# A change to a kernel

A Trainium2 kernel in raw Bass. Each change is traced through the code before it is run; then its result is given, and at the end why.

## The kernel

This version passes the check below. Parts that the changes do not touch are left out, as marked.

~~~python
from contextlib import ExitStack
from dataclasses import dataclass
from typing import Any
import numpy as np
import concourse.bass as bass
from concourse import mybir
P = 128
F32 = mybir.dt.float32
F32R = mybir.dt.float32r
I32 = mybir.dt.int32
ALU = mybir.AluOpType
ACT = mybir.ActivationFunctionType
B, S, E, H = 4, 1024, 512, 16
D = E // H
TOK = B * S
ET = E // P
HPG = P // D
CH = 512
NCH = TOK // CH
TT = CH // P
EPS = 1e-5
BASE_COUPLING = 0.1
INV_SQRT_D = float(np.float32(1.0) / np.sqrt(np.float32(D)))
QB = 256
# ... lines 25 to 28 left out
SB_FIRST, SB_END = 16512, 229344
SB_AM = SB_FIRST + 512
SB_V0 = SB_AM + 32768
SB_K0 = SB_V0 + 4096
SB_Q0 = SB_K0 + 16384
SB_Q1 = SB_Q0 + 4096
# ... lines 35 to 40 stand in the diff
        return
# ... lines 42 to 46 left out
class Placer:
    def __init__(self, nc, offset, end):
        self.nc, self.offset, self.end = nc, offset, end
    def __call__(self, name, shape, dt=F32):
        size = 4 * int(np.prod(shape[1:]))
        at, self.offset = self.offset, self.offset + (size + 31) // 32 * 32
        assert self.offset <= self.end, (name, self.offset, self.end)
        return self.nc.alloc_sbuf_tensor_at(name, shape, dt, offset=at)
@dataclass
class Weighted:
# ... lines 57 to 60 left out
    o_all: Any
    rinv_all: Any
    parts: Any
    o_stored: Any
    rinv_stored: Any
# ... lines 66 to 71 stand in the diff
    sp.wait_ge(w.step, 5 * n)
# ... lines 73 to 75 left out
    at = b * S + half * CH
# ... lines 77 to 93 left out
def store_weighted(sp, w, n):
# ... lines 95 to 98 left out
    for part, tile in enumerate((w.hi, w.lo)):
        sp.dma_start(w.parts[part, g * P:(g + 1) * P, at:at + CH], tile[:]).then_inc(w.stored, 16)
def make_identity(pool, ident, filled, ready):
    pool.memset(ident[:], 0.0).then_inc(filled, 1)
    pool.wait_ge(filled, 1)
    pool.affine_select(out=ident[:], in_=ident[:], compare_op=ALU.not_equal, fill=1.0,
                       base=0, pattern=[[-1, P]], channel_multiplier=1).then_inc(ready, 1)
def three_pass(pe, acc, w_hi, w_lo, r_hi, r_lo, first, last):
# ... lines 107 to 115 stand in the diff
        w_hi = sb("p_w_hi", [P, 3, ET, E], F32R)
        w_lo = sb("p_w_lo", [P, 3, ET, E], F32R)
        x_raw = sb("p_x_raw", [P, TT, E])
        c_raw = sb("p_c_raw", [P, ET, CH])
        c_hi = sb("p_c_hi", [P, ET, CH], F32R)
        c_lo = sb("p_c_lo", [P, ET, CH], F32R)
        xn = sb("p_xn", [P, TT, E])
        xT_hi = sb("p_xT_hi", [P, ET, CH], F32R)
        xT_lo = sb("p_xT_lo", [P, ET, CH], F32R)
        out_hi = sb("p_out_hi", [P, ET, CH], F32R)
        out_lo = sb("p_out_lo", [P, ET, CH], F32R)
        v_out = sb("p_v_out", [P, TT, E])
        bv_rows = sb("p_bv_rows", [P, E])
        bias_q = sb("p_bias_q", [P, ET])
        bias_k = sb("p_bias_k", [P, ET])
        stats = sb("p_stats", [P, TT, 6])
        mv = sb("p_mv", [P, TT, 2])
        var_eps = sb("p_var_eps", [P, TT])
        rstd = sb("p_rstd", [P, TT])
        minus_half = sb("p_minus_half", [P, TT])
        acc = ctx.enter_context(nc.psum_tensor("p_acc", [P, 4, CH], F32))
# ... lines 137 to 142 stand in the diff
        wk_tile_loaded = [sem(f"p_wk_tile_loaded{t}") for t in range(ET)]
# ... lines 144 to 151 left out
        mv_ready = sem("p_mv_ready")
        var_ready = sem("p_var_ready")
        rstd_ready = sem("p_rstd_ready")
# ... lines 155 to 218 left out
        def _(sp):
            for t in range(ET):
                sp.dma_start(c_raw[:, t, :], ctxT[0, t * P:(t + 1) * P, :]).then_inc(c_tile_loaded[t], 16)
            with nc.allow_non_contiguous_dma(reason="a bias of one element per partition"):
# ... lines 223 to 228 stand in the diff
                        return parts[part, m * P:(m + 1) * P, ds(c * CH, CH)]
                    sp.wait_ge(hi_ready, 2 * ET * c + h0 + m + 1)
                    sp.dma_start(tile(0), out_hi[:, m, :].bitcast(F32)).then_inc(stored[m], 16)
                    sp.wait_ge(acc_read, NACC * c + n0 + m + 1 + 4)
                    sp.dma_start(tile(1), out_lo[:, m, :].bitcast(F32)).then_inc(stored[m], 16)
# ... lines 234 to 278 left out
        def _(act):
# ... lines 280 to 297 left out
            def high_parts(c, n0, bias):
                for m in range(4):
                    wait(act, stored[m], 64 * c + (32 if n0 else 0))
                    act.wait_ge(acc_ready, NACC * c + n0 + m + 1)
                    act.activation(out_hi[:, m, :], acc[:, (n0 + m) % 4, :], ACT.Identity,
                                   bias=bias[:, m:m + 1]).then_inc(hi_ready, 1)
# ... lines 304 to 310 left out
                high_parts(c, 8, bias_q)
# ... lines 312 to 317 stand in the diff
            dve.sem_inc(acc_read, 4)
# ... lines 319 to 359 left out
            def chunk(c, more):
# ... lines 361 to 365 left out
                for m in range(4):
                    dve.wait_ge(acc_ready, NACC * c + 4 + m + 1)
                    dve.tensor_tensor(v_out[:, m, :], acc[:, m, :], bv_rows[:], ALU.add).then_inc(acc_read, 1)
# ... lines 369 to 373 left out
            chunk(0, True)
# ... lines 375 to 381 stand in the diff
    UG = UB * NQB
# ... lines 383 to 394 left out
    with ExitStack() as ctx:
        def sem(name):
            return ctx.enter_context(nc.semaphore(name))
        q_st1 = Placer(nc, SB_Q1, SB_WO)("a_q_st1", [P, HPG, QB], F32R)
        masks = Placer(nc, SB_WO, SB_ST)
        m_raw = masks("a_m_raw", [P, 2, S], I32)
        adj_raw = masks("a_adj_raw", [P, 2, S])
# ... lines 402 to 408 stand in the diff
        neg = sb("a_neg", [P, 2, S])
        prob = sb("a_prob", [P, NPROB, S])
# ... lines 411 to 417 stand in the diff
        rinvT = sb("a_rinvT", [UG, P])
        sc_ps = ctx.enter_context(nc.psum_tensor("a_sc_ps", [P, 2, S], F32))
# ... lines 420 to 423 left out
        v_loaded = [sem(f"a_v_loaded{n}") for n in range(2)]
# ... lines 425 to 431 stand in the diff
# ... lines 432 to 474 left out
        def _(sp):
# ... lines 476 to 483 stand in the diff
                sp.wait_ge(v_stored, 32 * (b + 1))
                sp.dma_start(v_sb[g % 2][:], v_all[b * S:(b + 1) * S, g * P:(g + 1) * P].rearrange("(t p) f -> p t f", p=P)
                             ).then_inc(v_loaded[g % 2], 16)
            def store_o(n):
                b, g, qb = n // BPB, n // NQB % GPB, n % NQB
                sp.wait_ge(o_ready, n + 2)
                sp.dma_start(weighted.o_all[g * P:(g + 1) * P, b * S + qb * QB:b * S + (qb + 1) * QB], o_sb[:, n % 2]).then_inc(o_stored[n % 2], 16)
# ... lines 491 to 507 left out
            def load_wo():
                sp.wait_ge(weighted.stored, 32 * WO_BEHIND)
                sp.dma_start(wo_raw[:], WoT.rearrange("(t p) f -> p t f", p=P)).then_inc(wo_loaded, 16)
            load_x(0)
            for t in range(NG * NQB):
# ... lines 513 to 515 left out
                if qb == 1 and G + 1 < NG:
# ... lines 517 to 522 stand in the diff
                if t + 2 in X_SLOTS:
                    store_x(X_SLOTS.index(t + 2))
                if weighted_at(t + 2) is not None:
                    store_weighted(sp, weighted, weighted_at(t + 2))
# ... lines 527 to 542 left out
        def _(pool):
# ... lines 544 to 559 left out
            def minus_infinity(b, t):
                pool.wait_ge(m_loaded[t % 2], 16 * (KT // 2 * (b - 1) + t // 2 + 1))
                pool.tensor_scalar(m_raw[:, t % 2, :].bitcast(F32), m_raw[:, t % 2, :], 0.0, -BIG,
                                   ALU.is_equal, ALU.mult).then_inc(big_ready, 1)
            def add_adj(b, t):
# ... lines 565 to 568 left out
# ... lines 569 to 577 stand in the diff
                pool.tensor_scalar(wo_t[:], wo_raw[:], SPLITTER, 0.0, ALU.mult, ALU.add).then_inc(wo_step, 1)
# ... lines 579 to 581 left out
                pool.tensor_tensor(wo_hi[:], wo_t[:], wo_d[:], ALU.subtract).then_inc(wo_step, 1)
                pool.wait_ge(wo_step, 3)
                pool.tensor_tensor(wo_lo[:], wo_raw[:], wo_hi[:].bitcast(F32), ALU.subtract).then_inc(wo_step, 1)
            def load_first_attention():
                pool.wait_ge(sc_ready, UG * (NG - 1))
                pool.wait_ge(weighted.stored, 32 * 2 * GPB)
                for part, tile in enumerate((X0_hi, X0_lo)):
                    pool.dma_start(tile[:], weighted.parts[part, :, 0:CH].rearrange("(t p) s -> p t s", p=P)).then_inc(X0_loaded, 16)
            for n in range(1, SLOTS):
                G, qb = n // NQB, n % NQB
                b = G // GPB
                if G < NG:
# ... lines 594 to 600 left out
                    if masks:
# ... lines 602 to 605 left out
                        if qb == NQB - 1:
# ... lines 607 to 612 stand in the diff
                    load_first_attention()
                if weighted_at(n) is not None:
                    split_weighted(pool, weighted, weighted_at(n))
# ... lines 616 to 686 left out
        def _(act):
            def read_transposes(p, r):
# ... lines 689 to 695 left out
# ... lines 696 to 703 stand in the diff
# ... lines 704 to 724 left out
# ... lines 725 to 732 stand in the diff
# ... lines 733 to 751 left out
            def step(p, r):
# ... lines 753 to 759 left out
                dve.tensor_tensor_reduce(out=neg[:, r % 2, :], in0=sc_ps[:, r % 2, :], in1=am[:, 2 * qb + qt, :],
                                         scale=-1.0, scalar=3.4e38, op0=ALU.add, op1=ALU.min,
# ... lines 762 to 768 left out
            for k in range(DVE_LAG, 0, -1):
# ... lines 770 to 777 stand in the diff
    GPB = H // HPG
# ... lines 779 to 785 stand in the diff
            return ctx.enter_context(nc.semaphore(name))
# ... lines 787 to 807 stand in the diff
# ... lines 808 to 811 left out
        def x_before(b):
            return xn if at_start(b) else x_rows
        x1 = [low(f"f_x1_{j}", [P, TT, E]) for j in range(NJ)]
        w2 = low("f_w2", [P, ET, F2])
        xn = [sb(f"f_xn{j}", [P, TT, E]) for j in range(NJ)]
        A = [sb("f_A0", [P, ET, CH]), w1_raw]
        Bt = [sb(f"f_B{j}", [P, ET, CH]) for j in range(NJ)]
        u = [sb(f"f_u{j}", [P, ET, CH]) for j in range(NJ)]
        h2 = [sb(f"f_h2_{j}", [P, 2, CH]) for j in range(NJ)]
        gw1 = h2[0][:].rearrange("p m (t f) -> p (m t) f", f=F2)
        gw2 = h2[1][:, 0, 0:2 * F3].rearrange("p (t f) -> p t f", f=F3)
        coef = sb("f_coef", [P, NJ, CH])
# ... lines 824 to 826 left out
# ... lines 827 to 837 stand in the diff
        g2 = sb("f_g2", [P, 1])
        g_tanh = sb("f_g_tanh", [P, 1])
        base = sb("f_base", [P, 1])
        cols = sb("f_cols", [P, NJ, 2 * TT])
        neg_cols = sb("f_neg_cols", [P, NJ, TT])
# ... lines 843 to 858 stand in the diff
        gw_loaded = sem("f_gw_loaded")
        o_ready = sem("f_o_ready")
# ... lines 861 to 867 stand in the diff
# ... lines 868 to 881 left out
        g2_ready = sem("f_g2_ready")
        gz3_ready = sem("f_gz3_ready")
        g3_ready = sem("f_g3_ready")
        base_ready = sem("f_base_ready")
# ... lines 886 to 888 left out
        h1_ready = sem("f_h1_ready")
        z2_ready = sem("f_z2_ready")
        h2_ready = sem("f_h2_ready")
        z3_ready = sem("f_z3_ready")
        h3_ready = sem("f_h3_ready")
        z4_ready = sem("f_z4_ready")
        t_ready = sem("f_t_ready")
        coef_step = sem("f_coef_step")
        cols_ps_ready = sem("f_cols_ps_ready")
        cols_ready = sem("f_cols_ready")
# ... lines 899 to 949 left out
        def _(pool):
            def load_attention(b, j):
                wait(pool, product_ready, 4 * ET * (NJ * (b - 1) + j + 1) if b else 0)
                pool.wait_ge(weighted.stored, 32 * 2 * GPB * (b + 1))
                for part, tile in enumerate((X_hi[j], X_lo[j])):
# ... lines 955 to 970 stand in the diff
            def split_pair(b, j, pair):
# ... lines 972 to 974 left out
                pool.tensor_tensor(pair_lo[:, pair, :], pair_raw[:, pair, :], pair_hi[:, pair, :].bitcast(F32), ALU.subtract).then_inc(pair_lo_ready, 1)
# ... lines 976 to 987 stand in the diff
# ... lines 988 to 999 left out
        def _(pe):
            def project(b, j, s):
                k = NJ * TT * b + TT * j + s
                if j > 0:
                    pe.wait_ge(x1_ready, k - TT + 1)
                for t in range(ET):
                    if s == 0 and t == 0:
                        pe.wait_ge(X_loaded[j], 32 * (b + 1))
                    last = three_pass(pe, acc[:, s, :], X_hi[j][:, t, s * P:(s + 1) * P], X_lo[j][:, t, s * P:(s + 1) * P],
                                      wo_hi[:, t, :], wo_lo[:, t, :], t == 0, t == ET - 1)
                last.then_inc(o_ready, 1)
# ... lines 1011 to 1046 left out
            def global_layer2(b):
                pe.wait_ge(g1_ready, b + 1)
                for t in range(2):
                    last = pe.matmul(z4[:, 1, 2:3], gw2[:, t, :], g1[:, t:t + 1], start=t == 0, stop=t == 1)
# ... lines 1051 to 1057 stand in the diff
                    if j == 0:
# ... lines 1059 to 1061 left out
                for t in tiles:
                    pe.wait_ge(h1_ready, ET * k + t + 1)
# ... lines 1064 to 1067 left out
            def layer3(b, n, j):
                k = turn(b, n, j)
                for t in range(2):
                    pe.wait_ge(h2_ready, 2 * k + t + 1)
                    last = pe.matmul(tr[:, j, :], w3[:, t, :], h2[j][:, t, :], start=t == 0, stop=t == 1)
                last.then_inc(z3_ready, 1)
            def layer4(b, n, j):
                k = turn(b, n, j)
# ... lines 1076 to 1082 stand in the diff
                    last = pe.matmul(tr[:, j, 2 * s:2 * s + 2], alpha[:, j, s * P:(s + 1) * P], ident[:, 0:P:P // 2], start=True, stop=True)
                last.then_inc(cols_ps_ready, 1)
# ... lines 1085 to 1093 stand in the diff
                project(b, 1, 2)
                transpose_x(b, 0, 0)
                transpose_x(b, 0, 1)
                project(b, 1, 3)
# ... lines 1098 to 1104 left out
                first_layer(b, 0, 3)
# ... lines 1106 to 1112 stand in the diff
                global_layer2(b)
# ... lines 1114 to 1116 left out
                for k in range(NJ * CYCLES):
# ... lines 1118 to 1120 left out
                    if k == NJ * CYCLES - 1:
                        columns(b, 0)
# ... lines 1123 to 1125 left out
            batches(pe, batch)
# ... lines 1127 to 1142 stand in the diff
                    last = act.activation(xn[j][:, s, :], x1[j][:, s, :], ACT.Identity, scale=rstd[:, s:s + 1], bias=shift[:, s:s + 1])
                last.then_inc(xn_ready, 1)
            def split_x(b, j, pair):
                for place in (2 * pair, 2 * pair + 1):
                    t = ORDER[place]
                    act.wait_ge(xT_ready, ET * (NJ * b + j) + place + 1)
                    act.activation(X_hi[j][:, t, :], xT_bank(place), ACT.Copy, accum_out=sums[:, j, t:t + 1]).then_inc(xT_hi_ready, 1)
# ... lines 1150 to 1159 left out
            def read_own(b, j, m):
                n = ET * (NJ * b + j) + m
                for bank, target in enumerate((Bt, A)):
                    act.wait_ge(product_ready, 4 * n + bank + 1)
                    act.activation(target[j][:, m, :], acc[:, bank, :], ACT.Copy).then_inc(own_read, 1)
            def first_cycle_h1(b, j, m):
# ... lines 1166 to 1185 stand in the diff
                split_pair(b, 0, 0)
# ... lines 1187 to 1200 left out
                read_own(b, 1, 0)
# ... lines 1202 to 1208 stand in the diff
                read_own(b, 1, 2)
# ... lines 1210 to 1219 stand in the diff
                    between = k > 0 and (k - 1) // NJ < CYCLES - 1
# ... lines 1221 to 1232 left out
            batches(act, batch)
# ... lines 1234 to 1247 stand in the diff
                dve.tensor_tensor(w1_lo[:, 0:2], w[:, 0:2], w1_hi[:, 0:2].bitcast(F32), ALU.subtract).then_inc(w1_lo_ready, 1)
                dve.wait_ge(w1_hi_ready, 4)
# ... lines 1250 to 1265 stand in the diff
                    last.then_inc(stats_ready, 1)
            def mean_var(b, j):
                k = NJ * b + j
                dve.wait_ge(stats_ready, k + 1)
# ... lines 1270 to 1275 stand in the diff
                    t = ORDER[place]
                    dve.wait_ge(xT_hi_ready, ET * k + place + 1)
                    if place == 2 * pair:
                        dve.wait_ge(pair_copied, 2 * k + pair + 1)
                    else:
                        dve.tensor_tensor(pair_raw[:, pair, :], pair_raw[:, pair, :], xT_bank(place), ALU.add).then_inc(pair_ready, 1)
                    dve.tensor_tensor(X_lo[j][:, t, :], xT_bank(place), X_hi[j][:, t, :].bitcast(F32), ALU.subtract).then_inc(xT_lo_ready, 1)
            def add_shared(b, j, m):
                n = ET * (NJ * b + j) + m
                for step, (target, op) in enumerate(((Bt, ALU.add), (A, ALU.add), (Bt, ALU.subtract), (A, ALU.add))):
# ... lines 1286 to 1290 left out
                    dve.tensor_tensor(target[j][:, m, :], target[j][:, m, :], acc[:, 2 + step // 2, :], op).then_inc(shared_read, 1)
            def coefficients(b, n, j):
                al, be, c = alpha[:, j, :], beta[:, j, :], coef[:, j, :]
                done = coef_steps(b, n, j) - (1, 4, 5)[n]
                dve.wait_ge(t_ready, turn(b, n, j) + 1)
# ... lines 1296 to 1304 stand in the diff
                    dve.tensor_tensor(be, be, c, ALU.add).then_inc(coef_step, 1)
                    dve.wait_ge(coef_step, done + 2)
                    dve.tensor_scalar(al, cross[:], -1.0, 1.0, ALU.mult, ALU.add).then_inc(coef_step, 1)
                else:
                    dve.tensor_tensor(c, c, al, ALU.mult).then_inc(coef_step, 1)
                    dve.wait_ge(coef_step, done + 3)
# ... lines 1311 to 1313 left out
            def mix(b, n, j):
# ... lines 1315 to 1322 left out
                def add(m):
# ... lines 1324 to 1327 left out
                    dve.tensor_tensor(u[j][:, m, :], u[j][:, m, :], other[j][:, m, :], ALU.add).then_inc(u_ready, 1)
                multiply(0)
                for m in range(1, ET):
                    multiply(m)
                    add(m - 1)
                add(ET - 1)
# ... lines 1334 to 1340 stand in the diff
            def finish(b, j, s):
                k = TT * (NJ * b + j) + s
                dve.scalar_tensor_tensor(u[j][:, s, :], xn[j][:, s, :], cols[:, j, 2 * s:2 * s + 1], x1[j][:, s, :], ALU.mult, ALU.add).then_inc(y_base, 1)
# ... lines 1344 to 1350 left out
            def batch(b, first, more):
                def finish_before(s):
                    if not first:
# ... lines 1354 to 1365 stand in the diff
                    prepare_weights()
                residual(b, 1, 0)
                finish_before(3)
                split_x(b, 0, 0)
                residual(b, 1, 1)
                split_x(b, 0, 1)
# ... lines 1372 to 1377 stand in the diff
                add_shared(b, 0, 2)
                split_x(b, 1, 1)
                dve.wait_ge(xT_hi_ready, NJ * ET * (b + 1))
                dve.tensor_tensor(total[:], sums[:, 0, :], sums[:, 1, :], ALU.add).then_inc(total_ready, 1)
                add_shared(b, 0, 3)
                add_shared(b, 1, 0)
                add_shared(b, 1, 1)
# ... lines 1385 to 1391 stand in the diff
                    if n < CYCLES - 1:
# ... lines 1393 to 1404 left out
def gated_block(nc, x, ctxT, mask, adj, WqT, bq, WkT, bk, WvT, g_xattn, g_ffn, bv, WoT, bo, cn_w1, cn_b1, cn_w2, cn_b2, cn_w3, cn_b3,
# ... lines 1406 to 1408 left out
    q_parts = scratch("q_parts", (2, E, TOK))
    k_parts = scratch("k_parts", (2, E, TOK))
    v_all = scratch("v_all", (TOK, E))
# ... lines 1412 to 1414 left out
    x_bo = scratch("x_bo", (TOK, E))
    def at(offset, name, shape, dt=F32):
        return nc.alloc_sbuf_tensor_at(name, shape, dt, offset=offset)
    ident = at(SB_FIRST, "ident", [P, P])
    am = at(SB_AM, "am", [P, S // P, S])
    v_first = at(SB_V0, "v_first", [P, S // P, P])
    k_first = at(SB_K0, "k_first", [P, HPG, S], F32R)
    q_first = at(SB_Q0, "q_first", [P, HPG, QB], F32R)
    X0_hi, X0_lo = at(SB_K0, "X0_hi", [P, ET, CH], F32R), at(SB_K0 + 8192, "X0_lo", [P, ET, CH], F32R)
    w1_raw = at(SB_Q0, "w1_raw", [P, ET, E])
# ... lines 1425 to 1430 stand in the diff
        stored = [sem(f"qk_stored{m}") for m in range(ET)]
        v_stored = sem("v_stored")
        x_bo_stored = sem("x_bo_stored")
        w1_loaded = sem("w1_loaded")
        X0_loaded = sem("X0_loaded")
# ... lines 1436 to 1446 stand in the diff
    from concourse.bass_utils import run_bass_kernel_spmd
    arrays = dict(
        x=x.reshape(TOK, E), mask=mask_Bx1xSxS2_ik1.reshape(TOK, S), adj=L0_xattn_adj,
        ctxT=ctx_1024.reshape(NCH, CH, E).transpose(0, 2, 1),
        WqT=L0_xattn_Wq.T, WkT=L0_xattn_Wk.T, WvT=L0_xattn_Wv.T, WoT=L0_xattn_Wo.T,
        bq=L0_xattn_bq, bk=L0_xattn_bk, bv=L0_xattn_bv, bo=L0_xattn_bo, g_xattn=g_xattn, g_ffn=g_ffn,
        adaptive_range=L0_ffn_adaptive_range)
# ... lines 1454 to 1461 left out
~~~

## The check

Each version is built for the chip and then run in the instruction-level simulator with its race detector on. The run must end, and the outputs must be finite and agree with the reference within bounds. A version can fail by a data race, a semaphore race, a deadlock, NaN or inf, wrong values, a read of memory that it has not written, or a refusal by the build. The simulator fills memory that was never written with NaN and refuses most reads of bytes that still belong to an earlier tile.

## Change 1, to the kernel above

~~~diff
--- before.py
+++ after.py
@@ -35,6 +35,7 @@
 SB_WO = SB_Q1 + 4096
 SB_ST = SB_WO + 16384
 SB_REST = SB_ST + 8192
+SB_SMALL = SB_END - 1536
 ds = bass.ds
 def wait(eng, sem, value):
     if isinstance(value, int) and value <= 0:
@@ -66,6 +67,23 @@
     loaded: Any
     step: Any
     stored: Any
+@dataclass
+class Small:
+    gate_x: Any
+    gate_f: Any
+    b1: Any
+    b2: Any
+    b3: Any
+    gb1: Any
+    gb2: Any
+    half_b4: Any
+    half_gb3: Any
+    range_3: Any
+    range_7: Any
+    w4_col: Any
+    gw3_col: Any
+    w4: Any
+    gw3: Any
 def load_weighted(sp, w, n):
     G, half = n // 2, n % 2
     b, g = G // (H // HPG), G % (H // HPG)
@@ -107,9 +125,9 @@
     pe.matmul(acc, w_hi, r_hi, start=first, stop=False)
     pe.matmul(acc, w_lo, r_hi, start=False, stop=False)
     return pe.matmul(acc, w_hi, r_lo, start=False, stop=last)
-def project_phase(nc, x, ctxT, WqT, bq, WkT, bk, WvT, bv, adj, mask, q_parts, k_parts, v_all, ident, am, k_first, q_first, v_first, stored, v_stored):
+def project_phase(nc, x, ctxT, WqT, bq, WkT, bk, WvT, bv, adj, mask, q_parts, k_parts, v_all, ident, am, k_first, q_first, v_first, stored, v_stored, small, g_xattn, g_ffn):
     with ExitStack() as ctx:
-        sb = Placer(nc, SB_Q1, SB_END)
+        sb = Placer(nc, SB_Q1, SB_SMALL)
         def sem(name):
             return ctx.enter_context(nc.semaphore(name))
         stage = sb("p_stage", [P, 2, ET, E])
@@ -137,6 +155,7 @@
         x_t = ctx.enter_context(nc.psum_tensor("p_x_t", [P, ET, CH], F32))
         w_loaded = [sem(f"p_w_loaded{n}") for n in range(3)]
         b_loaded = sem("p_b_loaded")
+        gate_loaded = sem("p_gate_loaded")
         x_loaded = sem("p_x_loaded")
         c_loaded = sem("p_c_loaded")
         c_tile_loaded = [sem(f"p_c_tile_loaded{t}") for t in range(ET)]
@@ -223,6 +242,8 @@
                 sp.dma_start(bias_q[:], bq.rearrange("(t p) -> p t", p=P)).then_inc(b_loaded, 16)
                 sp.dma_start(bias_k[:], bk.rearrange("(t p) -> p t", p=P)).then_inc(b_loaded, 16)
                 sp.dma_start(bv_rows[:], bv.partition_broadcast(P)).then_inc(b_loaded, 16)
+                sp.dma_start(small.gate_x[:], g_xattn.partition_broadcast(P)).then_inc(gate_loaded, 16)
+                sp.dma_start(small.gate_f[:], g_ffn.partition_broadcast(P)).then_inc(gate_loaded, 16)
             def store_parts(c, parts, n0, h0):
                 for m in range(ET):
                     def tile(part):
@@ -312,6 +333,9 @@
             chunk(0, True)
             with act.Fori(1, NCH - 1) as c:
                 chunk(c, True)
+            act.wait_ge(gate_loaded, 32)
+            for gate in (small.gate_x, small.gate_f):
+                act.activation(gate[:], gate[:], ACT.Tanh)
             chunk(NCH - 1, False)
         @block.vector
         def _(dve):
@@ -375,7 +399,7 @@
             with dve.Fori(1, NCH - 1) as c:
                 chunk(c, True)
             chunk(NCH - 1, False)
-def attention_phase(nc, x, adj, mask, g_xattn, bo, WoT, cn_w1, q_parts, k_parts, v_all, ident, am, k_first, q_first, v_first, stored, v_stored,
+def attention_phase(nc, x, adj, mask, small, small_arrays, bo, WoT, cn_w1, q_parts, k_parts, v_all, ident, am, k_first, q_first, v_first, stored, v_stored,
                     weighted, x_bo, st_rows, x_bo_stored, wo_hi, wo_lo, w1_raw, w1_loaded, X0_hi, X0_lo, X0_loaded):
     NQB = S // QB
     UB = HPG * QB // P
@@ -402,7 +426,7 @@
         wo_raw = Placer(nc, SB_ST, SB_REST)("a_wo_raw", [P, TT, E])
         temps = Placer(nc, SB_WO, SB_ST)
         wo_d, wo_t = temps("a_wo_d", [P, TT, E]), temps("a_wo_t", [P, TT, E])
-        sb = Placer(nc, SB_REST, SB_END)
+        sb = Placer(nc, SB_REST, SB_SMALL)
         q_st = [q_first, q_st1] + [sb(f"a_q_st{n}", [P, HPG, QB], F32R) for n in range(2, NQB)]
         k_st = [k_first, sb("a_k_st1", [P, HPG, S], F32R)]
         v_sb = [v_first, sb("a_v1", [P, KT, P])]
@@ -411,7 +435,6 @@
         probT = sb("a_probT", [P, 2, HPG, KT, QB])
         o_sb = sb("a_o", [P, 2, QB])
         gated_bo = sb("a_gated_bo", [P, E])
-        gate_x = sb("a_gate_x", [P, 1])
         row_min = sb("a_row_min", [P, 2])
         row_sum = sb("a_row_sum", [P, 2, UG])
         rinv = sb("a_rinv", [P, P])
@@ -425,7 +448,8 @@
         adj_loaded = [sem(f"a_adj_loaded{n}") for n in range(2)]
         m_loaded = [sem(f"a_m_loaded{n}") for n in range(2)]
         bo_loaded = sem("a_bo_loaded")
-        gate_ready = sem("a_gate_ready")
+        small_loaded = sem("a_small_loaded")
+        small_halved = sem("a_small_halved")
         bo_ready = sem("a_bo_ready")
         st_loaded = sem("a_st_loaded")
         bo_added = sem("a_bo_added")
@@ -476,8 +500,16 @@
             for n in range(2):
                 sp.sem_inc(o_stored[n], 16)
             sp.sem_inc(rinv_stored, 16)
-            sp.dma_start(gate_x[:], g_xattn.partition_broadcast(P)).then_inc(bo_loaded, 16)
             sp.dma_start(gated_bo[:], bo.partition_broadcast(P)).then_inc(bo_loaded, 16)
+            def load_small():
+                b1, b2, b3, b4, w4, gb1, gb2, gb3, gw3, adaptive_range = small_arrays
+                with nc.allow_non_contiguous_dma(reason="a bias of one element per partition"):
+                    for tile, array in ((small.b1, b1), (small.b2, b2), (small.b3, b3), (small.gb1, gb1), (small.gb2, gb2)):
+                        sp.dma_start(tile[:], array.rearrange("(t p) -> p t", p=P)).then_inc(small_loaded, 16)
+                    for tile, array in ((small.range_3, adaptive_range), (small.half_b4, b4), (small.half_gb3, gb3)):
+                        sp.dma_start(tile[:], array.partition_broadcast(P)).then_inc(small_loaded, 16)
+                    sp.dma_start(small.w4_col[:], w4).then_inc(small_loaded, 16)
+                    sp.dma_start(small.gw3_col[:], gw3).then_inc(small_loaded, 16)
             def load_v(G):
                 b, g = G // GPB, G % GPB
                 wait(sp, pv_ready, NQB * (G - 1))
@@ -517,6 +549,8 @@
                     load_v(G + 1)
                 if qb == 1 and G:
                     store_rinv(G - 1)
+                if t == 3:
+                    load_small()
                 if G % GPB == GPB - 1 and G + 1 < NG:
                     load_masks(G // GPB + 1, 2 * qb)
                     load_masks(G // GPB + 1, 2 * qb + 1)
@@ -569,9 +603,20 @@
                 pool.tensor_tensor(am[:, t, :], m_raw[:, t % 2, :].bitcast(F32), adj_raw[:, t % 2, :], ALU.add).then_inc(am_built, 1)
             def add_bias(c):
                 if c == 0:
+                    pool.wait_ge(bo_loaded, 16)
+                    pool.tensor_tensor(gated_bo[:], gated_bo[:], small.gate_x[:].to_broadcast([P, E]), ALU.mult).then_inc(bo_ready, 1)
                     pool.wait_ge(bo_ready, 1)
                 pool.wait_ge(st_loaded, 16 * (c + 1))
                 pool.tensor_tensor(st_rows[:], st_rows[:], gated_bo[:].unsqueeze(1).to_broadcast([P, TT, E]), ALU.add).then_inc(bo_added, 1)
+            def prepare_small():
+                pool.wait_ge(small_loaded, 16 * 10)
+                for tile in (small.half_b4, small.half_gb3):
+                    pool.tensor_scalar(tile[:], tile[:], 0.5, 0.0, ALU.mult, ALU.add)
+                pool.tensor_scalar(small.range_7[:], small.range_3[:], 0.7, 0.0, ALU.mult, ALU.add).then_inc(small_halved, 1)
+                pool.wait_ge(small_halved, 1)
+                pool.tensor_scalar(small.range_3[:], small.range_3[:], 0.3, 0.0, ALU.mult, ALU.add)
+                pool.tensor_scalar(small.w4[:], small.w4_col[:].to_broadcast([P, P]), 1.0, 0.0, ALU.mult, ALU.add)
+                pool.tensor_scalar(small.gw3[:], small.gw3_col[:].to_broadcast([P, P]), 1.0, 0.0, ALU.mult, ALU.add)
             def split_wo():
                 pool.wait_ge(wo_loaded, 16)
                 pool.wait_ge(am_built, KT * (B - 1))
@@ -607,6 +652,8 @@
                             pool.sem_inc(am_ready, BPB - NQB)
                 if n in X_SLOTS:
                     add_bias(X_SLOTS.index(n))
+                if n == 7:
+                    prepare_small()
                 if n == WO_SLOT:
                     split_wo()
                 if n == NG * NQB:
@@ -696,8 +743,6 @@
                 act.activation(probT[:, (r // UB) % 2, h, 0:4, qt * P:(qt + 1) * P],
                                tr_ps[:, 0, :].rearrange("p (t q) -> p t q", t=4), ACT.Copy).then_inc(tr_read[0], 1)
             act.sem_inc(o_ready, 1)
-            act.wait_ge(bo_loaded, 32)
-            act.activation(gate_x[:], gate_x[:], ACT.Tanh).then_inc(gate_ready, 1)
             def read_output(blk, par, first):
                 if first:
                     return
@@ -725,8 +770,6 @@
         def _(dve):
             dve.memset(rinv[:], 1.0).then_inc(rinv_filled, 1)
             dve.wait_ge(rinv_filled, 1)
-            dve.wait_ge(gate_ready, 1)
-            dve.tensor_scalar(gated_bo[:], gated_bo[:], gate_x[:], None, ALU.mult).then_inc(bo_ready, 1)
             def read_transposes(p, r):
                 if not exists(p, r):
                     return
@@ -770,8 +813,8 @@
                 read_transposes(NPAIR - 1, PAIR - k)
             inverse_sums(NG, 1, False)
             read_rinv(NG, False)
-def ffn_phase(nc, weighted, x_bo, x_bo_stored, g_xattn, g_ffn, ident, wo_hi, wo_lo, w1_raw, w1_loaded, X0_hi, X0_lo, X0_loaded, cn_w1, cn_b1, cn_w2, cn_b2, cn_w3, cn_b3, cn_w4, cn_b4,
-              gc_w1, gc_b1, gc_w2, gc_b2, gc_w3, gc_b3, adaptive_range, out):
+def ffn_phase(nc, weighted, x_bo, x_bo_stored, small, ident, wo_hi, wo_lo, w1_raw, w1_loaded, X0_hi, X0_lo, X0_loaded,
+              cn_w2, cn_w3, gc_w1, gc_w2, out):
     NJ = S // CH
     F2, F3 = E // 2, E // 4
     CYCLES = 3
@@ -779,7 +822,7 @@
     LATE = 2 * (B * GPB - 2)
     ORDER = (0, 2, 1, 3)
     with ExitStack() as ctx:
-        low, staged, sb = Placer(nc, SB_AM, SB_K0), Placer(nc, SB_ST, SB_REST), Placer(nc, SB_REST, SB_END)
+        low, staged, sb = Placer(nc, SB_AM, SB_K0), Placer(nc, SB_ST, SB_REST), Placer(nc, SB_REST, SB_SMALL)
         def ps(name, shape):
             return ctx.enter_context(nc.psum_tensor(name, shape, F32))
         def sem(name):
@@ -787,21 +830,6 @@
         w1_hi = sb("f_w1_hi", [P, 6, E], F32R)
         w1_lo = sb("f_w1_lo", [P, 6, E], F32R)
         w3 = sb("f_w3", [P, 2, F3])
-        w4_col = sb("f_w4_col", [P, 1])
-        w4 = sb("f_w4", [P, P])
-        gw3_col = sb("f_gw3_col", [P, 1])
-        gw3 = sb("f_gw3", [P, P])
-        b1 = sb("f_b1", [P, ET])
-        b2 = sb("f_b2", [P, 2])
-        b3 = sb("f_b3", [P, 1])
-        half_b4 = sb("f_half_b4", [P, 1])
-        gb1 = sb("f_gb1", [P, 2])
-        gb2 = sb("f_gb2", [P, 1])
-        half_gb3 = sb("f_half_gb3", [P, 1])
-        gate_x = sb("f_gate_x", [P, 1])
-        gate_f = sb("f_gate_f", [P, 1])
-        range_3 = sb("f_range_3", [P, 1])
-        range_7 = sb("f_range_7", [P, 1])
         X_hi = [X0_hi, low("f_X_hi1", [P, ET, CH], F32R)]
         X_lo = [X0_lo, low("f_X_lo1", [P, ET, CH], F32R)]
         x_rows = [staged("f_x_rows0", [P, TT, E]), sb("f_x_rows1", [P, TT, E])]
@@ -827,11 +855,8 @@
         cross = sb("f_cross", [P, CH])
         stats = sb("f_stats", [P, TT, 6])
         mv = sb("f_mv", [P, TT, 2])
-        var_eps = sb("f_var_eps", [P, TT])
-        neg_mean = sb("f_neg_mean", [P, TT])
         rstd = sb("f_rstd", [P, TT])
         shift = sb("f_shift", [P, TT])
-        minus_half = sb("f_minus_half", [P, TT])
         sums = sb("f_sums", [P, NJ, ET])
         total = sb("f_total", [P, ET])
         g1 = sb("f_g1", [P, 2])
@@ -843,16 +868,10 @@
         acc = ps("f_acc", [P, 4, CH])
         tr = ps("f_tr", [P, 2, CH])
         z4 = ps("f_z4", [P, NJ, CH])
-        small_loaded = sem("f_small_loaded")
-        gate_x_ready = sem("f_gate_x_ready")
         w_loaded = sem("f_w_loaded")
         X_loaded = [X0_loaded, sem("f_X_loaded1")]
         x_loaded = [sem(f"f_x_loaded{j}") for j in range(NJ)]
         y_stored = [sem(f"f_y_stored{j}") for j in range(NJ)]
-        filled = sem("f_filled")
-        gate_f_ready = sem("f_gate_f_ready")
-        scaled = sem("f_scaled")
-        copied = sem("f_copied")
         w1_hi_ready = sem("f_w1_hi_ready")
         w1_lo_ready = sem("f_w1_lo_ready")
         w1_sums_ready = sem("f_w1_sums_ready")
@@ -861,7 +880,6 @@
         x1_ready = sem("f_x1_ready")
         stats_ready = sem("f_stats_ready")
         mv_ready = sem("f_mv_ready")
-        var_ready = sem("f_var_ready")
         rstd_ready = sem("f_rstd_ready")
         shift_ready = sem("f_shift_ready")
         xn_ready = sem("f_xn_ready")
@@ -955,16 +973,6 @@
                     src = weighted.parts[part, :, b * S + j * CH:b * S + (j + 1) * CH].rearrange("(t p) s -> p t s", p=P)
                     pool.dma_start(tile[:], src).then_inc(X_loaded[j], 16)
             load_attention(0, 1)
-            with nc.allow_non_contiguous_dma(reason="a bias of one element per partition"):
-                pool.dma_start(gate_x[:], g_xattn.partition_broadcast(P)).then_inc(small_loaded, 16)
-                for tile, array in ((b1, cn_b1), (b2, cn_b2), (b3, cn_b3), (gb1, gc_b1), (gb2, gc_b2)):
-                    pool.dma_start(tile[:], array.rearrange("(t p) -> p t", p=P)).then_inc(small_loaded, 16)
-                for tile, array in ((gate_f, g_ffn), (range_3, adaptive_range), (half_b4, cn_b4), (half_gb3, gc_b3)):
-                    pool.dma_start(tile[:], array.partition_broadcast(P)).then_inc(small_loaded, 16)
-                pool.dma_start(w4_col[:], cn_w4).then_inc(small_loaded, 16)
-                pool.dma_start(gw3_col[:], gc_w3).then_inc(small_loaded, 16)
-            pool.memset(minus_half[:], -0.5).then_inc(filled, 1)
-            pool.wait_ge(filled, 1)
             pool.wait_ge(w1_loaded, 16)
             pool.tensor_tensor(A[0][:, 0:2, :], A[1][:, 2:4, :], A[1][:, 0:2, :], ALU.subtract).then_inc(w1_sums_ready, 1)
             pool.tensor_tensor(A[0][:, 2:4, :], A[1][:, 0:2, :], A[1][:, 2:4, :], ALU.add).then_inc(w1_sums_ready, 1)
@@ -976,12 +984,7 @@
             def inverse_std(b, j):
                 k = NJ * b + j
                 pool.wait_ge(mv_ready, k + 1)
-                pool.tensor_scalar(var_eps[:], mv[:, :, 1], EPS, 1.0, ALU.add, ALU.mult).then_inc(var_ready, 1)
-                pool.tensor_scalar(neg_mean[:], mv[:, :, 0], -1.0, 0.0, ALU.mult, ALU.add).then_inc(var_ready, 1)
-                pool.wait_ge(var_ready, 2 * k + 2)
-                pool.tensor_tensor(rstd[:], var_eps[:], minus_half[:], ALU.pow).then_inc(rstd_ready, 1)
-                pool.wait_ge(rstd_ready, k + 1)
-                pool.tensor_tensor(shift[:], neg_mean[:], rstd[:], ALU.mult).then_inc(shift_ready, 1)
+                pool.tensor_scalar(rstd[:], mv[:, :, 1], EPS, -0.5, ALU.add, ALU.pow).then_inc(rstd_ready, 1)
             def batch(b, first, more):
                 inverse_std(b, 0)
                 split_pair(b, 0, 0)
@@ -1051,7 +1054,7 @@
                 last.then_inc(gz2_ready, 1)
             def global_layer3(b):
                 pe.wait_ge(g2_ready, b + 1)
-                pe.matmul(z4[:, 1, 3:4], gw3[:], g2[:], start=True, stop=True).then_inc(gz3_ready, 1)
+                pe.matmul(z4[:, 1, 3:4], small.gw3[:], g2[:], start=True, stop=True).then_inc(gz3_ready, 1)
             def layer2(b, n, j, tiles):
                 k = turn(b, n, j)
                 if n == 0 and 0 in tiles:
@@ -1076,7 +1079,7 @@
                 pe.wait_ge(h3_ready, k + 1)
                 if n == 0:
                     pe.wait_ge(g3_ready, b + 1)
-                pe.matmul(z4[:, j, :], w4[:], h2[j][:, 0, :], start=True, stop=True).then_inc(z4_ready, 1)
+                pe.matmul(z4[:, j, :], small.w4[:], h2[j][:, 0, :], start=True, stop=True).then_inc(z4_ready, 1)
             def columns(b, j):
                 pe.wait_ge(coef_step, coef_steps(b, CYCLES - 1, j))
                 for s in range(TT):
@@ -1085,9 +1088,9 @@
             def batch(b, first, more):
                 project(b, 0, 0)
                 project(b, 0, 1)
+                project(b, 0, 2)
                 if not first:
                     columns(b - 1, 1)
-                project(b, 0, 2)
                 project(b, 0, 3)
                 project(b, 1, 0)
                 project(b, 1, 1)
@@ -1106,7 +1109,6 @@
                 first_layer(b, 1, 0)
                 if first:
                     pe.wait_ge(w_loaded, 32)
-                    pe.wait_ge(copied, 2)
                 global_layer1(b)
                 first_layer(b, 1, 1)
                 first_layer(b, 1, 2)
@@ -1127,16 +1129,12 @@
             columns(B - 1, 1)
         @block.scalar
         def _(act):
-            act.wait_ge(small_loaded, 16 * 12)
-            act.activation(gate_x[:], gate_x[:], ACT.Tanh).then_inc(gate_x_ready, 1)
-            act.activation(gate_f[:], gate_f[:], ACT.Tanh).then_inc(gate_f_ready, 1)
             act.wait_ge(w1_loaded, 16)
             act.activation(w1_hi[:, 0:2], A[1][:, 0:2], ACT.Copy).then_inc(w1_hi_ready, 1)
             act.wait_ge(w1_sums_ready, 2)
             act.activation(w1_hi[:, 2:4], A[0][:, 0:2], ACT.Copy).then_inc(w1_hi_ready, 1)
             act.activation(w1_hi[:, 4], A[0][:, 2], ACT.Copy, scale=-1.0).then_inc(w1_hi_ready, 1)
             act.activation(w1_hi[:, 5], A[0][:, 3], ACT.Copy).then_inc(w1_hi_ready, 1)
-            act.wait_ge(scaled, 3)
             def normalise(b, j):
                 act.wait_ge(shift_ready, NJ * b + j + 1)
                 for s in range(TT):
@@ -1166,20 +1164,20 @@
                 if m == 0:
                     wait(act, y_stored[j], 16 * b)
                 act.wait_ge(shared_read, 4 * (ET * (NJ * b + j) + m) + 4)
-                act.activation(u[j][:, m, :], A[j][:, m, :], ACT.Gelu, bias=b1[:, m:m + 1]).then_inc(h1_ready, 1)
+                act.activation(u[j][:, m, :], A[j][:, m, :], ACT.Gelu, bias=small.b1[:, m:m + 1]).then_inc(h1_ready, 1)
             def h1(b, n, j, m):
                 k = ((CYCLES - 1) * b + n - 1) * NJ + j
                 act.wait_ge(u_ready, ET * k + m + 1)
-                act.activation(u[j][:, m, :], u[j][:, m, :], ACT.Gelu, bias=b1[:, m:m + 1]).then_inc(h1_ready, 1)
+                act.activation(u[j][:, m, :], u[j][:, m, :], ACT.Gelu, bias=small.b1[:, m:m + 1]).then_inc(h1_ready, 1)
             def h2_half(b, n, j, m):
                 act.wait_ge(z2_ready, 2 * turn(b, n, j) + m + 1)
-                act.activation(h2[j][:, m, :], acc[:, 2 * j + m, :], ACT.Gelu, bias=b2[:, m:m + 1]).then_inc(h2_ready, 1)
+                act.activation(h2[j][:, m, :], acc[:, 2 * j + m, :], ACT.Gelu, bias=small.b2[:, m:m + 1]).then_inc(h2_ready, 1)
             def h3_all(b, n, j):
                 act.wait_ge(z3_ready, turn(b, n, j) + 1)
-                act.activation(h2[j][:, 0, :], tr[:, j, :], ACT.Gelu, bias=b3[:]).then_inc(h3_ready, 1)
+                act.activation(h2[j][:, 0, :], tr[:, j, :], ACT.Gelu, bias=small.b3[:]).then_inc(h3_ready, 1)
             def gate(b, n, j):
                 act.wait_ge(z4_ready, turn(b, n, j) + 1)
-                act.activation(coef[:, j, :], z4[:, j, :], ACT.Tanh, scale=0.5, bias=half_b4[:]).then_inc(t_ready, 1)
+                act.activation(coef[:, j, :], z4[:, j, :], ACT.Tanh, scale=0.5, bias=small.half_b4[:]).then_inc(t_ready, 1)
             def batch(b, first, more):
                 normalise(b, 0)
                 split_x(b, 0, 0)
@@ -1202,7 +1200,7 @@
                 first_cycle_h1(b, 0, 3)
                 act.wait_ge(gz1_ready, b + 1)
                 for m in range(2):
-                    last = act.activation(g1[:, m:m + 1], z4[:, 1, m:m + 1], ACT.Gelu, scale=1.0 / S, bias=gb1[:, m:m + 1])
+                    last = act.activation(g1[:, m:m + 1], z4[:, 1, m:m + 1], ACT.Gelu, scale=1.0 / S, bias=small.gb1[:, m:m + 1])
                 last.then_inc(g1_ready, 1)
                 read_own(b, 1, 1)
                 first_cycle_h1(b, 1, 0)
@@ -1210,10 +1208,10 @@
                 first_cycle_h1(b, 1, 1)
                 read_own(b, 1, 3)
                 act.wait_ge(gz2_ready, b + 1)
-                act.activation(g2[:], z4[:, 1, 2:3], ACT.Gelu, bias=gb2[:]).then_inc(g2_ready, 1)
+                act.activation(g2[:], z4[:, 1, 2:3], ACT.Gelu, bias=small.gb2[:]).then_inc(g2_ready, 1)
                 first_cycle_h1(b, 1, 2)
                 act.wait_ge(gz3_ready, b + 1)
-                act.activation(g_tanh[:], z4[:, 1, 3:4], ACT.Tanh, scale=0.5, bias=half_gb3[:]).then_inc(g3_ready, 1)
+                act.activation(g_tanh[:], z4[:, 1, 3:4], ACT.Tanh, scale=0.5, bias=small.half_gb3[:]).then_inc(g3_ready, 1)
                 first_cycle_h1(b, 1, 3)
                 for k in range(NJ * CYCLES):
                     n, j = k // NJ, k % NJ
@@ -1234,14 +1232,6 @@
         @block.vector
         def _(dve):
             def prepare_weights():
-                dve.wait_ge(small_loaded, 16 * 12)
-                dve.tensor_scalar(half_b4[:], half_b4[:], 0.5, None, ALU.mult).then_inc(scaled, 1)
-                dve.tensor_scalar(half_gb3[:], half_gb3[:], 0.5, None, ALU.mult).then_inc(scaled, 1)
-                dve.tensor_scalar(range_7[:], range_3[:], 0.7, None, ALU.mult).then_inc(scaled, 1)
-                dve.wait_ge(scaled, 3)
-                dve.tensor_scalar(range_3[:], range_3[:], 0.3, None, ALU.mult).then_inc(copied, 1)
-                dve.tensor_copy(w4[:], w4_col[:].to_broadcast([P, P])).then_inc(copied, 1)
-                dve.tensor_copy(gw3[:], gw3_col[:].to_broadcast([P, P])).then_inc(copied, 1)
                 dve.wait_ge(w1_loaded, 16)
                 w, w_sums = A[1], A[0]
                 dve.wait_ge(w1_hi_ready, 1)
@@ -1250,16 +1240,12 @@
                 dve.tensor_tensor(w1_lo[:, 2:4], w_sums[:, 0:2], w1_hi[:, 2:4].bitcast(F32), ALU.subtract)
                 dve.scalar_tensor_tensor(w1_lo[:, 4], w_sums[:, 2], -1.0, w1_hi[:, 4].bitcast(F32), ALU.mult, ALU.subtract)
                 dve.tensor_tensor(w1_lo[:, 5], w_sums[:, 3], w1_hi[:, 5].bitcast(F32), ALU.subtract).then_inc(w1_lo_ready, 1)
-                dve.wait_ge(copied, 3)
-                dve.wait_ge(gate_f_ready, 1)
             def residual(b, j, s):
                 k = NJ * TT * b + TT * j + s
-                if k == 0:
-                    dve.wait_ge(gate_x_ready, 1)
                 if s == 0:
                     dve.wait_ge(x_loaded[j], 16 * (b + 1))
                 dve.wait_ge(o_ready, k + 1)
-                dve.scalar_tensor_tensor(x1[j][:, s, :], acc[:, s, :], gate_x[:], x_before(b)[j][:, s, :], ALU.mult, ALU.add).then_inc(x1_ready, 1)
+                dve.scalar_tensor_tensor(x1[j][:, s, :], acc[:, s, :], small.gate_x[:], x_before(b)[j][:, s, :], ALU.mult, ALU.add).then_inc(x1_ready, 1)
                 dve.wait_ge(x1_ready, k + 1)
                 last = dve.bn_stats(stats[:, s, :], x1[j][:, s, :])
                 if s == TT - 1:
@@ -1270,6 +1256,10 @@
                 for s in range(TT):
                     last = dve.bn_aggr(mv[:, s, :], stats[:, s, :])
                 last.then_inc(mv_ready, 1)
+            def mean_shift(b, j):
+                k = NJ * b + j
+                dve.wait_ge(rstd_ready, k + 1)
+                dve.scalar_tensor_tensor(shift[:], mv[:, :, 0], -1.0, rstd[:], ALU.mult, ALU.mult).then_inc(shift_ready, 1)
             def split_x(b, j, pair):
                 k = NJ * b + j
                 for place in (2 * pair, 2 * pair + 1):
@@ -1296,9 +1286,9 @@
                 if n == 0:
                     if j == 0:
                         dve.wait_ge(base_ready, b + 1)
-                    dve.tensor_scalar(be, c, range_3[:], base[:], ALU.mult, ALU.add).then_inc(coef_step, 1)
+                    dve.tensor_scalar(be, c, small.range_3[:], base[:], ALU.mult, ALU.add).then_inc(coef_step, 1)
                     return
-                dve.tensor_scalar(c, c, range_3[:], base[:], ALU.mult, ALU.add).then_inc(coef_step, 1)
+                dve.tensor_scalar(c, c, small.range_3[:], base[:], ALU.mult, ALU.add).then_inc(coef_step, 1)
                 dve.wait_ge(coef_step, done + 1)
                 dve.tensor_tensor(cross[:], c, be, ALU.mult).then_inc(coef_step, 1)
                 if n == 1:
@@ -1334,7 +1324,7 @@
             def gated_columns(b, j):
                 k = NJ * b + j
                 dve.wait_ge(cols_ps_ready, k + 1)
-                dve.tensor_scalar(cols[:, j, :], tr[:, j, 0:2 * TT], gate_f[:], None, ALU.mult).then_inc(cols_ready, 1)
+                dve.tensor_scalar(cols[:, j, :], tr[:, j, 0:2 * TT], small.gate_f[:], None, ALU.mult).then_inc(cols_ready, 1)
                 dve.wait_ge(cols_ready, 2 * k + 1)
                 dve.tensor_scalar(neg_cols[:, j, :], cols[:, j, 1:2 * TT:2], -1.0, None, ALU.mult).then_inc(cols_ready, 1)
                 dve.wait_ge(cols_ready, 2 * k + 2)
@@ -1354,12 +1344,13 @@
                         finish(b - 1, 1, s)
                 residual(b, 0, 0)
                 residual(b, 0, 1)
+                residual(b, 0, 2)
                 if not first:
                     gated_columns(b - 1, 1)
-                finish_before(0)
-                residual(b, 0, 2)
                 residual(b, 0, 3)
                 mean_var(b, 0)
+                mean_shift(b, 0)
+                finish_before(0)
                 finish_before(1)
                 finish_before(2)
                 if first:
@@ -1372,6 +1363,7 @@
                 residual(b, 1, 2)
                 residual(b, 1, 3)
                 mean_var(b, 1)
+                mean_shift(b, 1)
                 add_shared(b, 0, 0)
                 add_shared(b, 0, 1)
                 split_x(b, 1, 0)
@@ -1385,7 +1377,7 @@
                 add_shared(b, 1, 2)
                 add_shared(b, 1, 3)
                 dve.wait_ge(g3_ready, b + 1)
-                dve.tensor_scalar(base[:], g_tanh[:], range_7[:], BASE_COUPLING, ALU.mult, ALU.add).then_inc(base_ready, 1)
+                dve.tensor_scalar(base[:], g_tanh[:], small.range_7[:], BASE_COUPLING, ALU.mult, ALU.add).then_inc(base_ready, 1)
                 for k in range(NJ * CYCLES):
                     n, j = k // NJ, k % NJ
                     coefficients(b, n, j)
@@ -1425,6 +1417,9 @@
     wo_hi, wo_lo = at(SB_WO, "wo_hi", [P, ET, E], F32R), at(SB_WO + 8192, "wo_lo", [P, ET, E], F32R)
     st_rows = at(SB_ST, "st_rows", [P, TT, E])
     st = [at(SB_ST + 2048 * n, f"st_{name}", [P, CH]) for n, name in enumerate(("o", "rinv", "hi", "lo"))]
+    place = Placer(nc, SB_SMALL, SB_END)
+    columns = dict(gate_x=1, gate_f=1, b1=ET, b2=2, b3=1, gb1=2, gb2=1, half_b4=1, half_gb3=1, range_3=1, range_7=1, w4_col=1, gw3_col=1, w4=P, gw3=P)
+    small = Small(**{name: place(f"small_{name}", [P, width]) for name, width in columns.items()})
     with ExitStack() as ctx:
         def sem(name):
             return ctx.enter_context(nc.semaphore(name))
@@ -1436,11 +1431,11 @@
         weighted = Weighted(*st, o_all, rinv_all, att_parts, [sem(f"o_stored{n}") for n in range(2)], sem("rinv_stored"),
                             sem("weighted_loaded"), sem("weighted_step"), sem("weighted_stored"))
         project_phase(nc, x, ctxT, WqT, bq, WkT, bk, WvT, bv, adj, mask, q_parts, k_parts, v_all, ident, am, k_first, q_first, v_first,
-                      stored, v_stored)
-        attention_phase(nc, x, adj, mask, g_xattn, bo, WoT, cn_w1, q_parts, k_parts, v_all, ident, am, k_first, q_first, v_first,
+                      stored, v_stored, small, g_xattn, g_ffn)
+        attention_phase(nc, x, adj, mask, small, (cn_b1, cn_b2, cn_b3, cn_b4, cn_w4, gc_b1, gc_b2, gc_b3, gc_w3, adaptive_range), bo, WoT, cn_w1, q_parts, k_parts, v_all, ident, am, k_first, q_first, v_first,
                         stored, v_stored, weighted, x_bo, st_rows, x_bo_stored, wo_hi, wo_lo, w1_raw, w1_loaded, X0_hi, X0_lo, X0_loaded)
-        ffn_phase(nc, weighted, x_bo, x_bo_stored, g_xattn, g_ffn, ident, wo_hi, wo_lo, w1_raw, w1_loaded, X0_hi, X0_lo, X0_loaded,
-                  cn_w1, cn_b1, cn_w2, cn_b2, cn_w3, cn_b3, cn_w4, cn_b4, gc_w1, gc_b1, gc_w2, gc_b2, gc_w3, gc_b3, adaptive_range, out)
+        ffn_phase(nc, weighted, x_bo, x_bo_stored, small, ident, wo_hi, wo_lo, w1_raw, w1_loaded, X0_hi, X0_lo, X0_loaded,
+                  cn_w2, cn_w3, gc_w1, gc_w2, out)
 def kernel(x, ctx_1024, mask_Bx1xSxS2_ik1, g_xattn, g_ffn, L0_xattn_adj, L0_xattn_Wq, L0_xattn_bq, L0_xattn_Wk, L0_xattn_bk,
            L0_xattn_Wv, L0_xattn_bv, L0_xattn_Wo, L0_xattn_bo, L0_ffn_adaptive_range, **ffn):
     import concourse.bacc as bacc
~~~

### Trace

1. The diff in order:
- `SB_SMALL = SB_END - 1536` and the `Small` dataclass are added.
- project_phase: the Placer now ends at `SB_SMALL`. It gains `gate_loaded`, two gate DMAs, and two in-place Tanh on ScalarE.
- attention_phase: the Placer is shortened and its `gate_x` and `gate_ready` go. `small_loaded`, `small_halved`, `load_small` (SP, t == 3) and `prepare_small` (Pool, n == 7) are new. The gated_bo product moves from VectorE to Pool.
- ffn_phase: fifteen small tiles, three statistics tiles and their semaphores go. `inverse_std` becomes one op, and `mean_shift` on VectorE writes `shift`.
- PE: `columns(b - 1, 1)` moves after `project(b, 0, 2)`.
- VectorE: `gated_columns` moves after `residual(b, 0, 2)`, and `finish_before(0)` after `mean_shift(b, 0)`.
- gated_block: allocates `small` and passes it on.

2. Space for `small`. Thirteen narrow tiles of 4 to 16 bytes round to 32 each, giving 416. `w4` and `gw3` are 512 each. The total is 1440, within 1536.

3. Space in project_phase. SB_Q1 is 16512+512+32768+4096+16384+4096 = 74368 and SB_SMALL is 227808, so 153440 are available. Use: stage 16384, weights 49152, x_raw and c_raw 16384, c_hi/c_lo 16384, xn 8192, xT 16384, out 16384, v_out 8192, bv_rows 2048, seven small tiles 288. The sum is 149792, leaving 3648.

4. Space in attention_phase. SB_REST is 103040, so 124768 remain. q_st 8192, k 16384, v 4096, neg 8192, probT 65536, o 2048, gated_bo 2048, row_min 32, row_sum 256, rinv 512, rinvT 512 make 107808, plus 4096·NPROB. The old limit was 126304 with 32 more for gate_x, so NPROB is at most 4. At 4 the new total is 124192, with 576 left.

5. Space in ffn_phase. Its `sb` loses 1536 bytes. Removed are the fifteen tiles (1440) and `var_eps`, `neg_mean`, `minus_half` (96), which is exactly 1536. If the old layout fitted, this one fits.

6. Gates. Both DMAs raise `gate_loaded`, and `act.wait_ge(gate_loaded, 32)` needs the full 32, so no partial count passes. The Tanh ops write in place without an increment. Their first reader is Pool in `add_bias(0)`, in the next phase. The phases already reuse one another's bytes from SB_Q1 upward, so the phase boundary must order them; the lines that close a phase are left out. `gate_f` is read only in ffn.

7. gated_bo on Pool. `bo_loaded` now gets one DMA, and `pool.wait_ge(bo_loaded, 16)` matches it. The product raises `bo_ready`, and Pool waits `bo_ready` 1 before the next op reads gated_bo, which covers the Trainium skill's warning that consecutive Pool instructions are no barrier between Q7 cores. Both operands are in SBUF. The broadcast is a zero step in the free dimension.

8. load_small and prepare_small. Five bias loads, three broadcasts and two columns are ten DMAs, 160, which equals `16 * 10`. Is the range_3 overwrite ordered after range_7 reads it? `pool.wait_ge(small_halved, 1)` stands between. `w4` reads `w4_col`, covered by the DMA wait. Pool slot 7 waits on SP at t = 3. SP's earlier printed slot-related stores concern slots t + 2, at most 4 before that point, so no printed cycle exists. All other readers of these tiles are in ffn.

9. Removed waits in ffn, outside `inverse_std`: `small_loaded`, `gate_x_ready`, `gate_f_ready`, `scaled`, `copied`, `filled`. Each guarded a tile now prepared in an earlier phase, or `minus_half`, which is gone. `w1_loaded`, `w1_sums_ready` and `w1_hi_ready` waits stay on their engines. `cn_w1` is no longer passed to ffn, but attention still receives it with `w1_loaded`.

10. The statistics chain. VectorE writes `mv` and raises `mv_ready` to k+1; Pool computes (var + EPS)^-0.5 and raises `rstd_ready`; VectorE waits k+1 and writes -mean·rstd into `shift`; ScalarE waits `shift_ready`. So ScalarE sees rstd transitively. The values match the old formula. The old code already ran `ALU.pow` on Pool in tensor_tensor; the Trainium skill does not say whether pow as a second scalar op there is restricted. This leaves a small build doubt.

11. Can rstd or shift for k+1 overwrite what `normalise` k still reads? For (b, 1), VectorE first runs `split_x(b, 0, 1)`, which waits `xT_hi_ready`. ScalarE raises that after the transposes, and so after `normalise(b, 0)`. For (b+1, 0), `split_x(b, 1, 1)` does the same. Pool's next rstd write waits `mv_ready` from after that. `mv` is overwritten only after mean_shift's `shift_ready` fed the same chain. No race.

12. VectorE now waits on Pool: is there a cycle? For k = 0, Pool does w1 sums and then `inverse_std(0, 0)`, and needs nothing from VectorE but `mv_ready`. For (b, 1), Pool's middle lines are left out. Suppose `load_attention(b+1, 0)` preceded `inverse_std(b, 1)`: it would need all products of (b, 0), hence `add_shared(b, 0, 2)`, which already sat behind `split_x(b, 1, 0)` and so behind `normalise(b, 1)`. The old version would have hung too. So Pool's inverse_std comes early enough. For (b, 0) with b > 0, the risk is Pool's tail waiting for `finish(b-1, 1, 0)`, now behind `mean_shift(b, 0)`. The printed part of `finish` is all VectorE, and no printed Pool line waits `y_base`. Nothing printed closes a cycle.

13. Moved columns. `project(b, 0, 2)` writes acc bank 2 before `columns(b-1, 1)`. Was bank 2 still being read by ScalarE in `h2_half(b-1, 2, 1, 0)`? layer3 waits `h2_ready` up to 2k + 2 on PE. columns needs the coefficients, hence layer4 of that turn, and the printed opening of `batch` has no layer4, so those ran in the previous batch. Bank 2 is free.

14. `columns` writes tr bank 1, and `gated_columns` reads it and waits `cols_ready` 2k+1 before going on. The transposes need xn, hence `mean_shift(b, 0)`, which comes after that read on VectorE. PE order project 0,1,2, columns, project 3 matches VectorE order residual 0,1,2, gated_columns, residual 3, so neither waits backwards.

15. `finish(b-1, 1, s)` reads xn[1] and x1[1]. `residual(b, 1, 0)` writes only slice 0 after finish 0; slice 3 is written after finish 3. `normalise(b, 1)` is later still. ScalarE reuses u[1] behind `y_stored`. These orders hold.

16. Weighing. No certain fault was found. The riskiest new access is VectorE's read of rstd in `mean_shift`, closed by `dve.wait_ge(rstd_ready, k + 1)`. What remains is the unseen tail of Pool's batch and the legality of pow. The forecast is a pass.

Verdict before the run: it passes the check (chance of passing: 83 in 100).

### Result

The version was refused by the build.

~~~text
AssertionError: tensor_scalar on nc.gpsimd: op0=add and op1=pow must each be one of bypass, add, subtract, mult, max, min, is_equal, is_gt, is_ge, is_le, is_lt, the Pool engine's TENSOR_SCALAR op set (neuron-cc: NCC_IXCG966 "Instruction engine check failed (Pool)"; a bit-vector op pair is a Vector-engine-only form there, NCC_IBIR766). not_equal and the bit-vector ops run on nc.vector.tensor_scalar; divide, pow, mod and abs_max on neither engine's tensor_scalar
  line 1001, in _: batches(pool, batch)
  line 929, in batches: body(b, b == 0, b < B - 1)
  line 989, in batch: inverse_std(b, 0)
  line 987, in inverse_std: pool.tensor_scalar(rstd[:], mv[:, :, 1], EPS, -0.5, ALU.add, ALU.pow).then_inc(rstd_ready, 1)
~~~

## Why change 1 failed

Another version passed the same check. Against the failing version (the hunks that bear on the fault; 3 others are left out):

~~~diff
--- before.py
+++ after.py
@@ -855,8 +859,11 @@
         cross = sb("f_cross", [P, CH])
         stats = sb("f_stats", [P, TT, 6])
         mv = sb("f_mv", [P, TT, 2])
+        var_eps = sb("f_var_eps", [P, TT])
+        neg_mean = sb("f_neg_mean", [P, TT])
         rstd = sb("f_rstd", [P, TT])
         shift = sb("f_shift", [P, TT])
+        minus_half = sb("f_minus_half", [P, TT])
         sums = sb("f_sums", [P, NJ, ET])
         total = sb("f_total", [P, ET])
         g1 = sb("f_g1", [P, 2])
@@ -872,6 +879,7 @@
         X_loaded = [X0_loaded, sem("f_X_loaded1")]
         x_loaded = [sem(f"f_x_loaded{j}") for j in range(NJ)]
         y_stored = [sem(f"f_y_stored{j}") for j in range(NJ)]
+        filled = sem("f_filled")
         w1_hi_ready = sem("f_w1_hi_ready")
         w1_lo_ready = sem("f_w1_lo_ready")
         w1_sums_ready = sem("f_w1_sums_ready")
@@ -880,6 +888,7 @@
         x1_ready = sem("f_x1_ready")
         stats_ready = sem("f_stats_ready")
         mv_ready = sem("f_mv_ready")
+        var_ready = sem("f_var_ready")
         rstd_ready = sem("f_rstd_ready")
         shift_ready = sem("f_shift_ready")
         xn_ready = sem("f_xn_ready")
@@ -973,6 +982,8 @@
                     src = weighted.parts[part, :, b * S + j * CH:b * S + (j + 1) * CH].rearrange("(t p) s -> p t s", p=P)
                     pool.dma_start(tile[:], src).then_inc(X_loaded[j], 16)
             load_attention(0, 1)
+            pool.memset(minus_half[:], -0.5).then_inc(filled, 1)
+            pool.wait_ge(filled, 1)
             pool.wait_ge(w1_loaded, 16)
             pool.tensor_tensor(A[0][:, 0:2, :], A[1][:, 2:4, :], A[1][:, 0:2, :], ALU.subtract).then_inc(w1_sums_ready, 1)
             pool.tensor_tensor(A[0][:, 2:4, :], A[1][:, 0:2, :], A[1][:, 2:4, :], ALU.add).then_inc(w1_sums_ready, 1)
@@ -983,8 +994,10 @@
                 pool.tensor_tensor(pair_lo[:, pair, :], pair_raw[:, pair, :], pair_hi[:, pair, :].bitcast(F32), ALU.subtract).then_inc(pair_lo_ready, 1)
             def inverse_std(b, j):
                 k = NJ * b + j
-                pool.wait_ge(mv_ready, k + 1)
-                pool.tensor_scalar(rstd[:], mv[:, :, 1], EPS, -0.5, ALU.add, ALU.pow).then_inc(rstd_ready, 1)
+                pool.wait_ge(var_ready, 2 * k + 2)
+                pool.tensor_tensor(rstd[:], var_eps[:], minus_half[:], ALU.pow).then_inc(rstd_ready, 1)
+                pool.wait_ge(rstd_ready, k + 1)
+                pool.tensor_tensor(shift[:], neg_mean[:], rstd[:], ALU.mult).then_inc(shift_ready, 1)
             def batch(b, first, more):
                 inverse_std(b, 0)
                 split_pair(b, 0, 0)
@@ -1256,10 +1269,9 @@
                 for s in range(TT):
                     last = dve.bn_aggr(mv[:, s, :], stats[:, s, :])
                 last.then_inc(mv_ready, 1)
-            def mean_shift(b, j):
-                k = NJ * b + j
-                dve.wait_ge(rstd_ready, k + 1)
-                dve.scalar_tensor_tensor(shift[:], mv[:, :, 0], -1.0, rstd[:], ALU.mult, ALU.mult).then_inc(shift_ready, 1)
+                dve.wait_ge(mv_ready, k + 1)
+                dve.tensor_scalar(var_eps[:], mv[:, :, 1], EPS, None, ALU.add).then_inc(var_ready, 1)
+                dve.tensor_scalar(neg_mean[:], mv[:, :, 0], -1.0, None, ALU.mult).then_inc(var_ready, 1)
             def split_x(b, j, pair):
                 k = NJ * b + j
                 for place in (2 * pair, 2 * pair + 1):
@@ -1349,7 +1361,6 @@
                     gated_columns(b - 1, 1)
                 residual(b, 0, 3)
                 mean_var(b, 0)
-                mean_shift(b, 0)
                 finish_before(0)
                 finish_before(1)
                 finish_before(2)
@@ -1363,7 +1374,6 @@
                 residual(b, 1, 2)
                 residual(b, 1, 3)
                 mean_var(b, 1)
-                mean_shift(b, 1)
                 add_shared(b, 0, 0)
                 add_shared(b, 0, 1)
                 split_x(b, 1, 0)
~~~

The build stops in `inverse_std(b, 0)`, first traced at b = 0, on `pool.tensor_scalar(rstd[:], mv[:, :, 1], EPS, -0.5, ALU.add, ALU.pow)`. The deciding rule comes from the message: both ops of a Pool `tensor_scalar` must belong to a listed set, `bypass, add, subtract, mult, max, min` and five comparisons. `add` is in the set and `pow` is not. The message adds that `pow` runs on neither engine's `tensor_scalar`, so moving the same line to VectorE would be refused as well.

The old kernel raised to the power -0.5 through `pool.tensor_tensor(rstd[:], var_eps[:], minus_half[:], ALU.pow)`, with the exponent as a tile. That is a different instruction, and it passes the build. The change folded it into scalar form and deleted `minus_half`.

The repair cures the fault. It restores `minus_half`, its memset and the `filled` wait, and `tensor_tensor` with `ALU.pow`. VectorE now forms `var_eps` with a single `ALU.add` and `neg_mean` with a single `ALU.mult`, raising `var_ready` twice for Pool's wait of `2 * k + 2`. Pool forms `shift` again, so `mean_shift` goes. The formula is the same.

On a chip. The build refuses this version, so no program exists and nothing reaches a chip.

The trace in hindsight. Step 10 reached the right line and let it go: "the Trainium skill does not say whether pow as a second scalar op there is restricted. This leaves a small build doubt." It leaned on "The old code already ran `ALU.pow` on Pool in tensor_tensor", as though an op legal in one instruction were legal in another. Step 16 then weighed that doubt lightly and named the `rstd` read as the riskiest access.

The printed code gave a warning. The old `inverse_std` already used `tensor_scalar` with `ALU.add, ALU.mult` for `var_eps`, yet the kernel filled a whole `minus_half` tile with -0.5 to apply `pow`. Every other printed Pool `tensor_scalar` uses only `is_equal`, `mult` and `add`. So this line was the one new op and instruction pair on Pool.

Step 6 closed the phase order on the passing code's reuse of the same bytes, which does not by itself prove the order of the new Tanh writes. Step 9 rests on the same inference for the tiles that `prepare_small` writes, since the last of those writes raise no semaphore. The byte sums of steps 2 to 5 recount correctly. The ordering arguments of steps 11 to 15 are not run for this version.

To carry over. When a change fuses a Pool `tensor_tensor` with a constant tile into a `tensor_scalar`, check each op against the op set of that instruction on that engine; `pow` accepted in `tensor_tensor` says nothing of `tensor_scalar`.
